# Decoder layers: hyena, cross-attention, quantised FFN, scan, cross-attention, product-key experts

A Trainium2 kernel in raw Bass, and a series of changes to it. Each change is traced through the code, then its result is given.

Six sublayers run in order for two lanes, each lane with its own PSUM tensor, SBUF arena and semaphores. Each engine has its own program, and `in_turn` interleaves the two lanes by stage number when the instructions are emitted. In `experts`, the tensor engine writes key scores, the scalar engine copies them to `SIM`, the vector and scalar engines add key pairs into five slots of `WH`, and the vector engine keeps the sums that reach a threshold set from the eighth largest. PSUM banks 0 and 1 gather the transposed weights, while banks 2 and 3 form a ring whose entries are numbered by `RING`. `ring_full` and `ring_free` count ring entries filled and drained, and `wh_ready`, `wh_used` and `hw_ready` order the weights.

## The inputs

The reference program's inputs, by name, type and shape:

~~~text
x: float32 [4, 512, 128]
ctx_1024: float32 [4, 77, 128]
mask_BxSxS2_ik1: int32 [4, 512, 77]
L0_attn_w_in: float32 [128, 384]
L0_attn_b_in: float32 [384]
L0_attn_w_conv: float32 [384, 1, 3]
L0_attn_b_conv: float32 [384]
L0_attn_w1: float32 [3, 64]
L0_attn_b1: float32 [64]
L0_attn_w2: float32 [64, 64]
L0_attn_b2: float32 [64]
L0_attn_w3: float32 [64, 128]
L0_attn_filt_bias: float32 [128]
L0_attn_w_out: float32 [128, 128]
L0_attn_b_out: float32 [128]
L0_xattn_gamma: float32 [128]
L0_xattn_beta: float32 [128]
L0_ffn_w1: float32 [512, 128]
L0_ffn_b1: float32 [512]
L0_ffn_w2: float32 [128, 512]
L0_ffn_b2: float32 [128]
L1_attn_W_in: float32 [128, 512]
L1_attn_W_delta: float32 [256, 256]
L1_attn_b_delta: float32 [256]
L1_attn_W_B: float32 [256, 16]
L1_attn_W_C: float32 [256, 16]
L1_attn_A_log: float32 [256, 16]
L1_attn_D_param: float32 [256]
L1_attn_W_out: float32 [256, 128]
L1_xattn_Wq: float32 [128, 16, 64]
L1_xattn_Wk: float32 [128, 16, 64]
L1_xattn_Wv: float32 [128, 16, 64]
L1_xattn_Wo: float32 [16, 64, 128]
L1_xattn_bo: float32 [128]
L1_xattn_gq: float32 [64]
L1_xattn_gk: float32 [64]
L1_ffn_w_q: float32 [2048, 128]
L1_ffn_keys: float32 [8, 32, 2, 128]
L1_ffn_expert_down: float32 [1024, 128]
L1_ffn_expert_up: float32 [1024, 128]
L1_ffn_norm_w: float32 [128]
~~~

## The kernel

This version passes the check below. Parts that the changes do not touch are left out, as marked.

~~~python
from contextlib import ExitStack
import numpy as np
import concourse.bass as bass
from concourse import mybir
ALU = mybir.AluOpType
ACT = mybir.ActivationFunctionType
AX = mybir.AxisListType
F32 = mybir.dt.float32
BF16 = mybir.dt.bfloat16
I32 = mybir.dt.int32
P = 128
MASKED = -9000000000000000.0
ROUND = 12582912.0
def spread(ap, axis, n):
    dims = [list(d) for d in ap.ap]
    dims.insert(axis, [0, n])
    return bass.AP(ap.tensor, ap.offset, dims)
class Signals:
    def __init__(self, eng, step=None):
        self.eng, self.step, self.steps, self.seen = eng, step, 0, {}
    def next(self, sem, n=1):
        key = sem.name if hasattr(sem, "name") else str(sem)
        self.seen[key] = self.seen.get(key, 0) + n
        self.eng.wait_ge(sem, self.seen[key])
    def link(self, instruction):
        self.steps += 1
        instruction.then_inc(self.step, 1)
        self.eng.wait_ge(self.step, self.steps)
def decoder(nc, x, ctx_1024, mask_BxSxS2_ik1, L0_attn_w_in, L0_attn_b_in, L0_attn_w_conv,
# ... lines 30 to 36 left out
    B, S, D = x.shape
    C = ctx_1024.shape[1]
    NB = S // P
    FW = L0_attn_w2.shape[0]
    F = L0_ffn_w1.shape[0]
    FK = F // P
    DI = L1_attn_W_delta.shape[0]
    DJ = DI // P
    NS = L1_attn_W_B.shape[1]
    H, E = L1_xattn_Wq.shape[1:]
    HP = H * E // P
    PH, NK = L1_ffn_keys.shape[:2]
    NE = L1_ffn_expert_down.shape[0]
    EB = NE // P
    TOP = 8
    CANDIDATES = [(0, 1, 8), (1, 4, 4), (4, 8, 1)]
    NC = sum((i1 - i0) * nj for i0, i1, nj in CANDIDATES)
    LANES = 2
    LAG = 0
    WB = 5
    GB = 3
    POOL_LANE = 0
    PE_PAIRS = ()
    PE_HEADS = tuple(h + a for h in PE_PAIRS for a in range(2))
    ACT_HEADS = (4, 7)
    SLACK = -2.0 ** -20
    assert D == P and DJ == 2 and NE == NK * NK and 3 * 2 * NS <= P and F <= 512
    h_pad = nc.dram_tensor("h_pad", (3 * P,), F32, kind="Internal").ap()
    with ExitStack() as ctx:
        def sb(name, shape, dt=F32):
            return ctx.enter_context(nc.sbuf_tensor(name, shape, dt))
        def sem(name):
            return ctx.enter_context(nc.semaphore(name))
        def lanes(make, name, *a):
            return [make(f"{name}{s}", *a) for s in range(LANES)]
        PS = [ctx.enter_context(nc.psum_tensor(f"ps{s}", [P, 4, 512], F32)) for s in range(LANES)]
        ident = sb("ident", [P, P])
        ident_bf = sb("ident_bf", [P, P], BF16)
        ones = sb("ones", [P, P])
        pair_pick = sb("pair_pick", [P, HP, H])
        minus_half = sb("minus_half", [P, 64])
        row_pick = sb("row_pick", [96, 2 * NS, P], BF16)
        key_pick = sb("key_pick", [P, NK, NK])
        w_in = sb("w_in", [P, 2, P])
        conv_w = sb("conv_w", [P, 3, 3])
        conv_b = sb("conv_b", [P, 3])
        in_b = sb("in_b", [P, 3])
        f_w1 = sb("f_w1", [3, FW])
        f_b1 = sb("f_b1", [FW, 1])
# ... lines 86 to 130 left out
        X = lanes(sb, "x", [P, NB, P])
        R = lanes(sb, "r", [P, NB, P])
        R2 = lanes(sb, "r2", [P, NB, P])
        XT = lanes(sb, "xT", [P, S])
        CT = lanes(sb, "c", [C, P])
        CTT = lanes(sb, "cT", [P, C])
        MK = lanes(sb, "mask", [P, NB, C], I32)
        BNS = lanes(sb, "bns", [P, NB, 6])
        MV = lanes(sb, "mv", [P, NB, 2])
        VE = lanes(sb, "ve", [P, 64])
        RS = lanes(sb, "rs", [P, 64])
        ST = lanes(sb, "st", [P, 6, NB])
        WORDS = 14300
        mem = lanes(sb, "mem", [P, WORDS])
        def carve(arena, sizes):
            at, pieces = 0, {}
            for name, (rows, shape, dt) in sizes.items():
                n = int(np.prod(shape))
                words = n if dt is not BF16 else n // 2
                piece = arena[0:rows, at:at + words]
                if dt is BF16:
                    piece = piece.bitcast(BF16)
                if len(shape) > 1:
                    axes = "abcd"[:len(shape)]
                    piece = piece.rearrange(f"p ({' '.join(axes)}) -> p {' '.join(axes)}",
                                            **dict(zip(axes[1:], shape[1:])))
                pieces[name] = piece
                at += words
            assert at <= arena.shape[1], (at, arena.shape)
            return pieces
        def per_lane(**sizes):
            made = [carve(mem[s], sizes) for s in range(LANES)]
            return [[m[name] for m in made] for name in sizes]
# ... lines 164 to 167 left out
        _, LG, LE, PT = per_lane(
# ... lines 169 to 177 left out
        _, CSB = per_lane(front=(P, (7 * DJ * S + S // 2,), F32), csb=(P, (S,), F32))
        _, dA = per_lane(front=(P, (3 * DJ * S,), F32), da=(P, (2, DJ, S), F32))
        AT, SC, MX, RD = per_lane(
            at=(C, (2, 2, S), F32), sc=(P, (GB, 2, NB, C), F32), mx=(P, (2, NB), F32), rd=(P, (GB, 2, NB), F32))
        squares_end = HP * S + S
        assert squares_end >= 4 * S + GB * (2 * NB * C + 2 * NB) + 2 * NB
        _, AQ, KT, VW = per_lane(
            front=(P, (squares_end,), F32), aq=(P, (HP, S), F32), kt=(P, (HP, C), F32), vw=(C, (H, P), F32))
        KN, KQ = per_lane(kn=(C, (H, E), F32), kq=(C, (H, E), F32))
        QSQ, = per_lane(qsq=(P, (HP, S), F32))
        _, SSQ = per_lane(front=(P, (HP * S,), F32), ssq=(H, (S,), F32))
        SIM, OS, SUMS, T8, TT, TH, WH, GT, HWT, SIMT = per_lane(
            sim=(P, (NB, 2 * PH * NK), F32), os=(P, (NB, P), F32), sums=(P, (PH, NC), F32),
            t8=(P, (2, PH, TOP), F32), tt=(P, (PH, TOP), F32), th=(P, (PH,), F32),
            wh=(P, (WB, NE), F32), gt=(P, (EB, S), F32), hwT=(P, (EB, P), F32),
            simT=(P, (2, PH // 2, P), F32))
        prep = carve(mem[0], dict(q1_w=(P, (FK, P), F32), q2_w=(P, (F,), F32), q_t=(P, (F,), F32),
                                  p_q=(P, (2 * PH, P), F32), p_keys=(P, (2, 2, P), F32),
                                  p_keysT=(P, (4, P), F32), p_down=(P, (EB, P), F32), a_v=(P, (H * E,), F32),
                                  a_vT=(P, (HP, P), F32), a_o=(P, (HP, P), F32),
                                  q1_n=(P, (FK, P), BF16), q2_n=(P, (F,), BF16),
                                  taps=(P, (2 * P,), F32)))
# ... lines 200 to 220 left out
        def column(ap):
            return ap.rearrange("(p o) -> p o", o=1)
        def row(ap):
            return ap.rearrange("(o p) -> o p", o=1)
        def down(ap, n=P):
            return bass.AP(ap.tensor, ap.offset, [[0, n], *[list(d) for d in ap.ap]])
# ... lines 227 to 272 left out
        ALL_LOADED = 16 * len(loads)
        ALL_LATE = 16 * len(late_loads)
        with nc.Block() as block:
            @block.sync
            def _(sp):
                with nc.allow_non_contiguous_dma("small vectors down the partitions"):
                    for to, of in loads[0::2]:
                        sp.dma_start(to, of).then_inc(p_load, 16)
                    for to, of in late_loads:
                        sp.dma_start(to, of).then_inc(p_late, 16)
                sp.wait_ge(p_hrow, 1)
                sp.dma_start(row(h_pad), f_row[:]).then_inc(p_toe, 16)
                sp.wait_ge(p_toe, 16)
                sp.dma_start(taps[:], bass.AP(h_pad.tensor, 0, [[1, P], [1, 2 * P]])).then_inc(p_toe, 16)
            @block.gpsimd
            def _(pool):
# ... lines 289 to 293 left out
                                               fill=1.0, base=0, pattern=[[-1, P]], channel_multiplier=1))
                w.link(nc.gpsimd.memset(row_pick[:], 0.0))
                for g in range(3):
                    w.link(nc.gpsimd.affine_select(
                        out=row_pick[:], in_=row_pick[:], compare_op=ALU.not_equal, fill=1.0,
                        base=-2 * NS * g, pattern=[[-1, 2 * NS], [0, P]], channel_multiplier=1))
                w.link(nc.gpsimd.memset(key_pick[:], 0.0))
                for q in range(4):
                    w.link(nc.gpsimd.affine_select(
                        out=key_pick[:], in_=key_pick[:], compare_op=ALU.not_equal, fill=1.0, base=-q * NK,
                        pattern=([[0, NK], [-1, NK]] if q % 2 else [[-1, NK], [0, NK]]), channel_multiplier=1))
                w.link(nc.gpsimd.memset(pair_pick[:], 0.0))
                for j in range(HP):
                    nc.gpsimd.memset(pair_pick[0:E, j, 2 * j:2 * j + 1], 1.0)
                    nc.gpsimd.memset(pair_pick[E:2 * E, j, 2 * j + 1:2 * j + 2], 1.0)
                w.link(nc.gpsimd.memset(f_t[:], 0.0))
                for s in range(LANES):
                    w.link(nc.gpsimd.memset(VE[s][:], 1.0))
                nc.gpsimd.memset(f_row[:], 0.0).then_inc(p_const, 1)
            @block.tensor
            def _(pe):
                w = Signals(pe)
                pe.wait_ge(p_load, ALL_LOADED)
                pe.wait_ge(p_const, 1)
                pe.matmul(PS[0][0:FW, 0, 0:1], f_w1[:], f_t[:], start=True, stop=True).then_inc(p_pe, 1)
                pe.wait_ge(p_dve, 1)
                pe.matmul(PS[0][0:FW, 0, 1:2], f_w2[:], f_h1[:], start=True, stop=True).then_inc(p_pe, 1)
                pe.wait_ge(p_dve, 2)
                pe.matmul(PS[0][0:1, 0, 128:256], f_h2[:], f_w3[:, :], start=True, stop=True).then_inc(p_pe, 1)
                pe.wait_ge(p_dve, 3)
                pe.matmul(PS[0][:, 1, 0:2], ones[:], q_abs[:], start=True, stop=True).then_inc(p_pe, 1)
                for n in range(4):
                    mm = pe.transpose(PS[0][:, 2, n * P:(n + 1) * P], p_keys[:, n // 2, n % 2, :], ident[:])
# ... lines 327 to 357 left out
            @block.scalar
            def _(act):
                w = Signals(act, p_step_act)
                with nc.allow_non_contiguous_dma("small vectors down the partitions"):
                    for to, of in loads[1::2]:
                        act.dma_start(to, of).then_inc(p_load, 16)
                act.wait_ge(p_load, ALL_LOADED)
                act.wait_ge(p_const, 1)
                for n in range(2):
                    act.wait_ge(p_step_dve, n + 1)
                    nc.scalar.activation(f_e[:], f_z[:], ACT.Tanh, scale=0.5).then_inc(p_act, 1)
                w.link(nc.scalar.activation(f_decay[:], fb_row[:], ACT.Abs))
                nc.scalar.activation(f_decay[:], f_decay[:], ACT.Exp, scale=-0.0).then_inc(p_act, 1)
                nc.scalar.activation(m_aexp[:], m_alog[:], ACT.Exp).then_inc(p_act, 1)
                act.wait_ge(p_pe, 5)
                nc.scalar.activation(p_keysT[:].rearrange("p a b -> p (a b)"), PS[0][:, 2, :], ACT.Copy)\
                    .then_inc(p_act, 1)
                act.wait_ge(p_pe, 6)
                nc.scalar.activation(p_downT[:].rearrange("p (a b) -> p a b", a=2), PS[1][:, 0:2, :], ACT.Copy)\
                    .then_inc(p_act, 1)
                act.wait_ge(p_pe, 7)
                nc.scalar.activation(p_m[:], PS[0][:, 3, :], ACT.Copy)
                act.wait_ge(p_pe, 8)
                nc.scalar.activation(q1T[:], PS[1][:, 2, :].bitcast(BF16)[:, 0:F], ACT.Copy)
                nc.scalar.activation(q2T[:].rearrange("p a b -> p (a b)"),
                                     PS[1][:, 3, :].bitcast(BF16)[:, 0:F], ACT.Copy).then_inc(p_act, 1)
                act.wait_ge(p_pe, 9)
                nc.scalar.activation(a_vT[:].rearrange("p (a b) c -> p a (b c)", a=2), PS[1][:, 0:2, :], ACT.Copy)\
                    .then_inc(p_act, 1)
                act.wait_ge(p_pe, 10)
                for a in range(2):
                    for b in range(2):
                        nc.scalar.activation(a_vo[:, 8 * b:8 * b + 8, :].rearrange("p (j a) d -> p a j d", a=2)[:, a],
                                             PS[a][:, 2 + b, :].rearrange("p (j d) -> p j d", d=P), ACT.Copy)
            @block.vector
            def _(dve):
                w = Signals(dve, p_step_dve)
                dve.wait_ge(p_load, ALL_LOADED)
                dve.wait_ge(p_const, 1)
                for n, (b, h) in enumerate([(f_b1, f_h1), (f_b2, f_h2)]):
                    dve.wait_ge(p_pe, n + 1)
                    w.link(nc.vector.tensor_tensor(f_z[:], PS[0][0:FW, 0, n:n + 1], b[:], ALU.add))
                    dve.wait_ge(p_act, n + 1)
                    nc.vector.scalar_tensor_tensor(out=h[:], in0=f_e[:], scalar=1.0, in1=f_z[:],
                                                   op0=ALU.add, op1=ALU.mult)
                    dve.drain()
                    nc.vector.tensor_scalar(h[:], h[:], 0.5, None, ALU.mult).then_inc(p_dve, 1)
                nc.vector.tensor_copy(ident_bf[:], ident[:])
                nc.vector.tensor_reduce(q_abs[:, 0:1], q1_w[:].rearrange("p a b -> p (a b)"), AX.X, ALU.add,
                                        apply_absolute_value=True)
                nc.vector.tensor_reduce(q_abs[:, 1:2], q2_w[:], AX.X, ALU.add,
                                        apply_absolute_value=True).then_inc(p_dve, 1)
                dve.wait_ge(p_pe, 3)
                dve.wait_ge(p_act, 3)
                nc.vector.tensor_tensor(f_row[:, P:2 * P], PS[0][0:1, 0, 128:256][:, ::-1],
                                        f_decay[:, ::-1], ALU.mult).then_inc(p_hrow, 1)
                dve.wait_ge(p_pe, 4)
                w.link(nc.vector.tensor_scalar(q_clip[:], PS[0][:, 1, 0:2], 1.0 / (F * D), 1e-5,
                                               ALU.mult, ALU.max))
# ... lines 417 to 426 left out
                w.link(nc.vector.tensor_tensor(a_g[:], a_gq[:], a_gk[:], ALU.mult))
                w.link(nc.vector.tensor_scalar(a_g[:], a_g[:], float(E) ** -0.5, None, ALU.mult))
                dve.wait_ge(p_act, 4)
                nc.vector.tensor_scalar(m_A[:], m_aexp[:], -1.0, None, ALU.mult)
                dve.wait_ge(p_toe, 32)
                nc.vector.tensor_copy(toe[:], taps[:, ::-1])
        ring_order = [(3, "keys", 0, 0)]
        for k in range(NB):
            ring_order += [(8.8 + 20 * k + h + 0.01 * (2 * half + a), "sum", k, 2 * (h + a) + half)
                           for h in PE_PAIRS for half in range(2) for a in range(2)]
            if k == 0:
                ring_order += [(10.65 + e, "in", k, e) for e in range(EB)]
            else:
                ring_order += [(9.9 + 20 * k, "out", k - 1, 0)]
            if k + 1 < NB:
                ring_order += [(17.7 + 20 * k, "keys", k + 1, 0)]
        ring_order = sorted(ring_order) + [(90, "out", NB - 1, 0)]
        RING = {entry[1:]: n for n, entry in enumerate(ring_order)}
        def ring_bank(n):
            return 2 + n % 2
        def in_turn(program):
            runs = [program(s) for s in range(LANES)]
            stage = [next(r) for r in runs]
            while any(n is not None for n in stage):
                s = min((n + LAG * s, s) for s, n in enumerate(stage) if n is not None)[1]
                stage[s] = next(runs[s], None)
        def merged(*runs):
            stage = [next(r, None) for r in runs]
            while any(n is not None for n in stage):
                n, i = min((n, i) for i, n in enumerate(stage) if n is not None)
                yield n
                stage[i] = next(runs[i], None)
        def sublayers(phases):
            def program(s):
                for n, phase in enumerate(phases):
                    for stage in phase(s):
                        yield 100 * n + stage
            return program
# ... lines 465 to 487 left out
        def pe_program(block):
            @block.tensor
            def _(pe):
                w = Signals(pe)
                def G(n, s):
                    return sg[n][s]
                def turn(s, of, bank):
                    for k in range(NB):
                        mm = pe.transpose(PS[s][:, bank, k * P:(k + 1) * P], of[:, k, :], ident[:])
                    mm.then_inc(G("turned", s), 1)
                def hyena(s):
# ... lines 499 to 502 left out
                    pe.wait_ge(G("ctx_loaded", s), 16)
                    pe.transpose(ps[:, 3, 0:C], CT[s][:], ident[0:C, 0:C]).then_inc(G("turned", s), 1)
                    yield 1
                    w.next(G("xT_ready", s))
# ... lines 507 to 601 left out
                    def broadcast(row_n, bank, ready):
                        pe.matmul(ps[:, bank, :], row_pick[:, row_n, :], BCS[s][:], start=True, stop=True)\
                            .then_inc(G(ready, s), 1)
# ... lines 605 to 632 left out
                def cross1(s):
# ... lines 634 to 637 left out
                    for j in range(2):
                        pe.matmul(ps[0:C, 1 + j, :], CTT[s][:], a_k[:, j * 512:(j + 1) * 512],
                                  start=True, stop=True).then_inc(G("k_ready", s), 1)
                    def values(n):
                        pe.matmul(ps[0:C, (3, 0)[n % 2], :], CTT[s][:],
                                  a_vo[:, 4 * n:4 * n + 4, :].rearrange("p h d -> p (h d)"), start=True, stop=True)\
                            .then_inc(G("v_ready", s), 1)
# ... lines 645 to 659 left out
                    def squares(j):
                        w.next(G("qsq_ready", s))
                        return pe.matmul(ps[0:H, 3, :], pair_pick[:, j, :], QSQ[s][:, j, :],
                                         start=(j == 0), stop=(j == HP - 1))
# ... lines 664 to 684 left out
                    def scores(j):
                        if j >= 1:
                            w.next(G("s_drained", s))
                        for k in range(NB):
                            for a in range(2):
                                mm = pe.matmul(ps[:, a, k * C:(k + 1) * C],
                                               AQ[s][a * E:(a + 1) * E, j, k * P:(k + 1) * P],
                                               KT[s][a * E:(a + 1) * E, j, :], start=True, stop=True)
                        mm.then_inc(G("s_ready", s), 1)
                    def weights_turned(j, a):
                        if a == 0:
                            w.next(G("pn_ready", s))
                        if j or a:
                            w.next(G("wT_ready", s))
                        for k in range(NB):
                            mm = pe.transpose(ps[0:C, 2, k * P:(k + 1) * P], SC[s][:, j % GB, a, k, :], ident[:])
                        mm.then_inc(G("turned", s), 1)
                    def attended(j, a):
                        return pe.matmul(ps[:, 3, :], VW[s][:, 2 * j + a, :], AT[s][:, j % 2, a, :],
                                         start=(j == 0 and a == 0), stop=(j == HP - 1 and a == 1))
# ... lines 705 to 729 left out
                def experts(s):
# ... lines 731 to 737 left out
                    for k in range(NB):
                        pe.matmul(ps[:, k, :], XT[s][:, k * P:(k + 1) * P], p_m[:], start=True, stop=True)\
                            .then_inc(G("sim_ready", s), 1)
                    def ring(*entry):
                        n = RING[entry]
                        if n >= 2:
                            pe.wait_ge(G("ring_free", s), n - 1)
                        return ring_bank(n)
                    def keys_turned(k):
                        b = ring("keys", k, 0)
                        for q in range(PH // 2):
                            mm = pe.transpose(ps[:, b, q * P:(q + 1) * P], SIM[s][:, k, q * P:(q + 1) * P], ident[:])
                        mm.then_inc(G("ring_full", s), 1)
                    def key_sums(k, h, half):
                        rows = slice(h % 2 * 2 * NK, (h % 2 + 1) * 2 * NK)
                        pe.wait_ge(G("ring_free", s), RING["keys", k, 0] + 1)
                        pe.matmul(ps[:, ring("sum", k, 2 * h + half), :], SIMT[s][rows, k % 2, h // 2, :],
                                  key_pick[rows, half * (NK // 2):(half + 1) * (NK // 2), :]
                                  .rearrange("p i j -> p (i j)"), start=True, stop=True)\
                            .then_inc(G("ring_full", s), 1)
                    def expert_inputs(e):
                        pe.matmul(ps[:, ring("in", 0, e), :], p_downT[:, e * P:(e + 1) * P], XT[s][:], start=True, stop=True)\
                            .then_inc(G("ring_full", s), 1)
                    def outputs(k):
                        w.next(G("hw_ready", s))
                        b = ring("out", k, 0)
                        for e in range(EB):
                            mm = pe.matmul(ps[:, b, 0:P], HWT[s][:, e, :], p_up[:, e, :],
                                           start=(e == 0), stop=(e == EB - 1))
                        mm.then_inc(G("ring_full", s), 1)
                    def sums():
                        for k in range(NB):
                            for h in PE_PAIRS:
                                for half in range(2):
                                    for a in range(2):
                                        yield 8.8 + 20 * k + h + 0.01 * (2 * half + a)
                                        key_sums(k, h + a, half)
                    def others():
                        for e in range(EB):
                            yield 10.65 + e
                            expert_inputs(e)
                        for k in range(NB):
                            if k + 1 < NB:
                                yield 17.7 + 20 * k
                                keys_turned(k + 1)
                            yield 9.9 + 20 * (k + 1)
                            outputs(k)
                    def weights():
                        for k in range(NB):
                            for h in range(PH):
                                yield 10.6 + 20 * k + h
                                w.next(G("wh_ready", s))
                                if h == 0 and k >= 1:
                                    pe.wait_ge(G("hw_ready", s), k)
                                for e in range(EB):
                                    mm = pe.matmul(ps[:, e // 4, (e % 4) * P:(e % 4 + 1) * P],
                                                   WH[s][:, (k * PH + h) % WB, e * P:(e + 1) * P], ident[:],
                                                   start=(h == 0 and e % 4 == 0), stop=(h == PH - 1 and e % 4 == 3),
                                                   is_transpose=True, skip_group_check=True)
                                mm.then_inc(G("wh_used", s), 1)
                    yield 3
                    w.next(G("sim_sb", s), NB)
                    keys_turned(0)
                    yield from merged(sums(), others(), weights())
                in_turn(sublayers([hyena, cross0, bitffn, scan, cross1, experts]))
        def act_program(block):
            @block.scalar
            def _(act):
                w = Signals(act, act_step)
                def G(n, s):
                    return sg[n][s]
                def copy(to, of, signal=None, **kw):
                    ins = nc.scalar.activation(to, of, ACT.Copy, **kw)
                    if signal is not None:
                        ins.then_inc(signal, 1)
                    return ins
                def turned(s, to, of, ready, **kw):
                    w.next(G("turned", s))
                    copy(to, of, G(ready, s), **kw)
# ... lines 817 to 831 left out
                def cross0(s):
                    ps = PS[s]
                    yield 0
                    turned(s, XT[s][:], ps[:, 0, :], "xT_ready")
                    yield 1
                    w.next(G("l_ready", s))
                    nc.scalar.activation(LE[s][:], LG[s][:], ACT.Exp).then_inc(G("p_ready", s), 1)
                    yield 2
                    turned(s, PT[s][:], ps[0:C, 2, :], "pT_ready")
# ... lines 841 to 854 left out
                def scan(s):
                    ps = PS[s]
                    act.wait_ge(p_late, ALL_LATE)
                    yield 0
                    turned(s, XT[s][:], ps[:, 0, :], "xT_ready")
# ... lines 860 to 918 left out
                    def exponentials(j):
                        w.next(G("l_ready", s))
                        nc.scalar.activation(SC[s][:, j % GB].rearrange("p a b c -> p (a b c)"),
                                             SC[s][:, j % GB].rearrange("p a b c -> p (a b c)"), ACT.Exp)\
                            .then_inc(G("p_ready", s), 1)
# ... lines 924 to 935 left out
                def experts(s):
# ... lines 937 to 940 left out
                    for k in range(NB):
                        w.next(G("sim_ready", s))
                        copy(SIM[s][:, k, :], ps[:, k, :], G("sim_sb", s))
                    def ring(*entry):
                        n = RING[entry]
                        act.wait_ge(G("ring_full", s), n + 1)
                        return ps[:, ring_bank(n), :]
                    def keys_turned(k):
                        of = ring("keys", k, 0)
                        nc.scalar.activation(SIMT[s][:, k % 2].rearrange("p a b -> p (a b)"), of, ACT.Copy)\
                            .then_inc(G("ring_free", s), 1)
                    def key_sums(k, h, half):
                        n = k * PH + h
                        if n >= WB:
                            act.wait_ge(G("wh_used", s), n - WB + 1)
                        of = ring("sum", k, 2 * h + half)
                        copy(WH[s][:, n % WB, half * (NE // 2):(half + 1) * (NE // 2)], of, G("ring_free", s))
                    def own_sums():
                        for k in range(NB):
                            sims = SIM[s][:, k, :].rearrange("p (h a n) -> p a h n", a=2, h=PH)
                            for h in ACT_HEADS:
                                n = k * PH + h
                                for quarter in range(4):
                                    yield 6.5 + 20 * k + h + 0.9 * quarter
                                    if n >= WB and quarter == 0:
                                        act.wait_ge(G("wh_used", s), n - WB + 1)
                                    for i in range(quarter * NK // 4, (quarter + 1) * NK // 4):
                                        ins = nc.scalar.activation(WH[s][:, n % WB, i * NK:(i + 1) * NK],
                                                                   sims[:, 1, h, :], ACT.Identity,
                                                                   bias=sims[:, 0, h, i:i + 1])
                                ins.then_inc(G("asum_ready", s), 1)
                    def expert_inputs(e):
                        of = ring("in", 0, e)
                        nc.scalar.activation(GT[s][:, e, :], of, ACT.Gelu).then_inc(G("ring_free", s), 1)
                    def outputs(k):
                        of = ring("out", k, 0)
                        copy(OS[s][:, k, :], of[:, 0:P], G("ring_free", s))
                    def sums():
                        for k in range(NB):
                            for h in PE_PAIRS:
                                for half in range(2):
                                    for a in range(2):
                                        yield 8.8 + 20 * k + h + 0.01 * (2 * half + a)
                                        key_sums(k, h + a, half)
                    def others():
                        for e in range(EB):
                            yield 10.65 + e
                            expert_inputs(e)
                        for k in range(NB):
                            if k + 1 < NB:
                                yield 17.7 + 20 * k
                                keys_turned(k + 1)
                            yield 9.9 + 20 * (k + 1)
                            outputs(k)
                    yield 3
                    keys_turned(0)
                    yield from merged(sums(), others(), own_sums())
                in_turn(sublayers([hyena, cross0, bitffn, scan, cross1, experts]))
        def dve_program(block):
            @block.vector
            def _(dve):
                w = Signals(dve, dve_step)
                def G(n, s):
                    return sg[n][s]
                def statistics(s, of, eps):
                    for k in range(NB):
                        ins = nc.vector.bn_stats(BNS[s][:, k, :], of[:, k, :])
                    w.link(ins)
                    for k in range(NB):
                        ins = nc.vector.bn_aggr(MV[s][:, k, :], BNS[s][:, k, :])
                    w.link(ins)
                    nc.vector.tensor_scalar(VE[s][:, 0:NB], MV[s][:, :, 1], eps, None, ALU.add)\
                        .then_inc(G("var_ready", s), 1)
                def normalised(s, of, to):
                    w.next(G("rstd_ready", s))
                    for k in range(NB):
                        ins = nc.vector.tensor_scalar(to[:, k, :], of[:, k, :], MV[s][:, k, 0:1],
                                                      RS[s][:, k:k + 1], ALU.subtract, ALU.mult)
                    return ins
                def residual(s, of, bias):
                    w.link(nc.vector.tensor_tensor(R[s][:], of, X[s][:], ALU.add))
                    if bias is not None:
                        w.link(nc.vector.tensor_tensor(R[s][:], R[s][:], spread(bias[:], 1, NB), ALU.add))
                    statistics(s, R[s], 1e-5)
                def new_x(s):
                    normalised(s, R[s], X[s]).then_inc(G("x_ready", s), 1)
                    w.next(G("x_ready", s))
                def bank(s, n):
                    return PS[s][:, n, :].rearrange("p (k d) -> p k d", k=NB)
                def hyena(s):
                    ps = PS[s]
                    yield 1
                    dve.wait_ge(G("x_loaded", s), 16)
                    for j, c in enumerate((0, 2)):
                        w.next(G("conv0", s))
# ... lines 1036 to 1043 left out
                    w.next(G("v1_ready", s))
                    dve.wait_ge(G("mask_loaded", s), 16)
                    nc.vector.tensor_scalar(PEN[s][:], MK[s][:], 0, MASKED, ALU.is_equal, ALU.mult)
                    yield 3
# ... lines 1048 to 1052 left out
                    yield 4
                    dve.wait_ge(p_late, ALL_LATE)
                    w.next(G("o_ready", s))
                    residual(s, bank(s, 1), b_out)
# ... lines 1057 to 1082 left out
                def mean_squares(s, source, n):
                    nc.vector.tensor_scalar(VE[s][:, 0:NB], source, 1.0 / n, 1e-6, ALU.mult, ALU.add)\
                        .then_inc(G("var_ready", s), 1)
                def quantise_scales(s, deq):
                    w.next(G("rstd_ready", s))
                    w.link(nc.vector.tensor_tensor(ST[s][:, 1, :], ST[s][:, 0, :], RS[s][:, 0:NB], ALU.mult))
                    w.link(nc.vector.tensor_scalar(ST[s][:, 1, :], ST[s][:, 1, :], 1e-5, None, ALU.max))
                    w.link(nc.vector.reciprocal(ST[s][:, 3, :], ST[s][:, 1, :]))
                    nc.vector.tensor_scalar(ST[s][:, 5, :], ST[s][:, 1, :], deq, None, ALU.mult)
                    w.link(nc.vector.tensor_scalar(ST[s][:, 3, :], ST[s][:, 3, :], 127.0, None, ALU.mult))
# ... lines 1093 to 1206 left out
                def cross1(s):
# ... lines 1208 to 1230 left out
                    def logits(j):
                        raw = ps[:, 0:2, 0:NB * C].rearrange("p a (k c) -> p a k c", c=C)
                        to = SC[s][:, j % GB]
                        w.next(G("s_ready", s))
                        nc.vector.tensor_reduce(MX[s][:], raw, AX.X, ALU.max).then_inc(G("own_done", s), 1)
                        yield 0.1
                        w.next(G("own_done", s))
# ... lines 1238 to 1247 left out
                    def probabilities(j):
                        p, rd = SC[s][:, j % GB], RD[s][:, j % GB]
                        w.next(G("p_ready", s))
                        nc.vector.tensor_reduce(rd, p, AX.X, ALU.add).then_inc(G("own_done", s), 1)
                        yield 0.1
                        w.next(G("own_done", s))
                        nc.vector.reciprocal(rd, rd).then_inc(G("own_done", s), 1)
                        yield 0.2
                        w.next(G("own_done", s))
                        nc.vector.tensor_tensor(p, p, spread(rd, 3, C), ALU.mult).then_inc(G("pn_ready", s), 1)
                    def staged(stage, steps):
                        yield stage
                        for n in steps:
                            yield stage + n
# ... lines 1262 to 1271 left out
                def experts(s):
# ... lines 1273 to 1282 left out
                    def weighted(k):
                        dve.wait_ge(G("wh_used", s), (k + 1) * PH)
                        if k >= 1:
                            dve.wait_ge(G("ring_free", s), RING["out", k - 1, 0] + 1)
                        else:
                            dve.wait_ge(G("ring_free", s), RING["in", 0, EB - 1] + 1)
                        nc.vector.tensor_tensor(
                            HWT[s], ps[:, 0:2, :].rearrange("p a (b c) -> p (a b) c", c=P),
                            GT[s][:, :, k * P:(k + 1) * P], ALU.mult).then_inc(G("hw_ready", s), 1)
                    def best_keys(k):
                        w.next(G("sim_sb", s))
                        sims = SIM[s][:, k, :].rearrange("p (h a n) -> p a h n", a=2, h=PH)
                        for a in range(2):
                            for h in range(PH):
                                ins = nc.vector.max(T8[s][:, a, h, :], sims[:, a, h, :])
                        ins.then_inc(G("own_done", s), 1)
                    def thresholds(k):
# ... lines 1300 to 1303 left out
                            ins = nc.vector.tensor_tensor(
                                SUMS[s][:, :, c:c + n].rearrange("p h (i j) -> p h i j", j=nj),
                                spread(T8[s][:, 0, :, i0:i1], 3, nj), spread(T8[s][:, 1, :, 0:nj], 2, i1 - i0),
                                ALU.add)
                            c += n
                        w.link(ins)
                        nc.vector.tensor_reduce(TH[s][:], T8[s][:].rearrange("p a h r -> p h a r"), AX.XY, ALU.max,
                                                apply_absolute_value=True)
                        for h in range(PH):
                            ins = nc.vector.max(TT[s][:, h, :], SUMS[s][:, h, :])
                        w.link(ins)
                        w.link(nc.vector.scalar_tensor_tensor(out=TH[s][:], in0=TH[s][:], scalar=SLACK,
                                                              in1=TT[s][:, :, TOP - 1], op0=ALU.mult, op1=ALU.add))
                        w.link(nc.vector.tensor_scalar(TH[s][:], TH[s][:], 0.0, None, ALU.max))
                    def sums():
                        for k in range(NB):
                            sims = SIM[s][:, k, :].rearrange("p (h a n) -> p a h n", a=2, h=PH)
                            for h in range(PH):
                                if h not in PE_HEADS and h not in ACT_HEADS:
                                    n = k * PH + h
                                    yield (17.95 + 20 * (k - 1) if h == 0 and k >= 1 else 10 + 20 * k + h)
                                    if n >= WB:
                                        dve.wait_ge(G("wh_used", s), n - WB + 1)
                                    nc.vector.tensor_tensor(
                                        WH[s][:, n % WB, :].rearrange("p (i j) -> p i j", i=NK),
                                        spread(sims[:, 0, h, :], 2, NK), spread(sims[:, 1, h, :], 1, NK), ALU.add)\
                                        .then_inc(G("own_done", s), 1)
                    def weights():
                        for k in range(NB):
                            for h in range(PH):
                                wh = WH[s][:, (k * PH + h) % WB, :]
                                yield 10.5 + 20 * k + h
                                if h in PE_HEADS:
                                    dve.wait_ge(G("ring_free", s), RING["sum", k, 2 * h + 1] + 1)
                                elif h in ACT_HEADS:
                                    w.next(G("asum_ready", s))
                                else:
                                    w.next(G("own_done", s))
                                nc.vector.scalar_tensor_tensor(
                                    out=wh, in0=wh, scalar=TH[s][:, h:h + 1], in1=wh,
                                    op0=ALU.is_ge, op1=ALU.mult).then_inc(G("wh_ready", s), 1)
                            if k + 1 < NB:
                                yield 17.9 + 20 * k
                                best_keys(k + 1)
                                yield 17.92 + 20 * k
                                thresholds(k + 1)
                            yield 18 + 20 * k
                            weighted(k)
# ... lines 1352 to 1356 left out
                    yield 94
                    dve.wait_ge(G("ring_free", s), RING["out", NB - 1, 0] + 1)
                    residual(s, OS[s][:], None)
                    yield 95
                    new_x(s)
                in_turn(sublayers([hyena, cross0, bitffn, scan, cross1, experts]))
        def pool_program(block):
            @block.gpsimd
            def _(pool):
                w = Signals(pool)
                def rsqrt(s, rows, n, i=0):
                    if i == 0:
                        w.next(sg["var_ready"][s])
                    nc.gpsimd.tensor_tensor(RS[s][0:rows, i * n:(i + 1) * n], VE[s][0:rows, i * n:(i + 1) * n],
                                            minus_half[0:rows, 0:n], ALU.pow)\
                        .then_inc(sg["rstd_ready"][s], 1)
# ... lines 1373 to 1402 left out
_INS = ['x', 'ctx_1024', 'mask_BxSxS2_ik1', 'L0_attn_w_in', 'L0_attn_b_in', 'L0_attn_w_conv',
# ... lines 1404 to 1410 left out
def kernel(**inputs):
# ... lines 1412 to 1417 left out
    for name in _INS:
        a = _np.ascontiguousarray(inputs[name])
        arrays[f"in_{name}_dram"] = a
        args.append(nc.dram_tensor(f"in_{name}_dram", a.shape, _mybir.dt.from_np(a.dtype), kind="ExternalInput").ap())
    args.append(nc.dram_tensor("out_0_dram", inputs["x"].shape, F32, kind="ExternalOutput").ap())
# ... lines 1423 to 1426 left out
~~~

## The check

Each version is built for the chip and then run in the instruction-level simulator with its race detector on. The run must end, and the outputs must be finite and agree with the reference within bounds. A version can fail by a data race (a PSUM bank conflict among them), a semaphore race, a deadlock, NaN or inf, wrong values, a read of memory that it has not written, or a refusal by the build. The simulator fills memory that was never written with NaN and refuses most reads of bytes that still belong to an earlier tile.

## Change 1, to the kernel above

~~~diff
--- before.py
+++ after.py
@@ -1307,14 +1307,10 @@
                                 ALU.add)
                             c += n
                         w.link(ins)
-                        nc.vector.tensor_reduce(TH[s][:], T8[s][:].rearrange("p a h r -> p h a r"), AX.XY, ALU.max,
-                                                apply_absolute_value=True)
                         for h in range(PH):
                             ins = nc.vector.max(TT[s][:, h, :], SUMS[s][:, h, :])
                         w.link(ins)
-                        w.link(nc.vector.scalar_tensor_tensor(out=TH[s][:], in0=TH[s][:], scalar=SLACK,
-                                                              in1=TT[s][:, :, TOP - 1], op0=ALU.mult, op1=ALU.add))
-                        w.link(nc.vector.tensor_scalar(TH[s][:], TH[s][:], 0.0, None, ALU.max))
+                        w.link(nc.vector.tensor_scalar(TH[s][:], TT[s][:, :, TOP - 1], 0.0, None, ALU.max))
                     def sums():
                         for k in range(NB):
                             sims = SIM[s][:, k, :].rearrange("p (h a n) -> p a h n", a=2, h=PH)
~~~

The change computes TH as the last of the TOP values in TT clamped at zero, dropping the tensor_reduce over T8 and the SLACK term. Two things are to be checked: whether the tensor_scalar that writes TH reads a completed TT, and whether the sums in WH, from the vector and scalar engines, equal those in SUMS bit for bit where is_ge meets the threshold.

Eight `nc.vector.max` instructions write `TT`, one per head, and `w.link(ins)` attaches a step increment to the eighth and awaits it. The PSUM page of the Trainium skill states that the vector engine's queue is strict FIFO, and the kernel above already reads `TT` behind this one wait, so the other seven lie behind it too. The `tensor_scalar` then reads `TT[s][:, :, TOP - 1]`, and its own `w.link` finishes `TH` before `weights()` uses it as a scalar. The removed `tensor_reduce` fed only the removed SLACK step.

`T8` holds values selected from `SIM`, and `SUMS` adds them with fp32 `ALU.add`; the 24 candidates include every pair that can rank among the top eight. `PE_HEADS` is empty, so no sum in `WH` comes from a matmul. Six heads use the same vector add on the same operands. Heads 4 and 7 use `ACT.Identity` with a bias: scale and bias form one multiply-add with a single rounding, and with scale 1 that is the fp32 sum, which an identity segment returns unchanged. The eighth value equals its entry in `WH`, so `ALU.is_ge` keeps it without a margin.

Verdict: it passes the check.

Result: the version passed the check.

## Change 2, to the kernel above

~~~diff
--- before.py
+++ after.py
@@ -777,9 +777,6 @@
                             yield 10.65 + e
                             expert_inputs(e)
                         for k in range(NB):
-                            if k + 1 < NB:
-                                yield 17.7 + 20 * k
-                                keys_turned(k + 1)
                             yield 9.9 + 20 * (k + 1)
                             outputs(k)
                     def weights():
@@ -797,8 +794,7 @@
                                 mm.then_inc(G("wh_used", s), 1)
                     yield 3
                     w.next(G("sim_sb", s), NB)
-                    keys_turned(0)
-                    yield from merged(sums(), others(), weights())
+                    yield from merged(others(), weights())
                 in_turn(sublayers([hyena, cross0, bitffn, scan, cross1, experts]))
         def act_program(block):
             @block.scalar
~~~

The change removes the tensor engine's calls of keys_turned and its sums() from the merge, leaving ring_order and the scalar and vector programs as they were. Two things are to be checked: whether ring_full reaches the n + 1 that each scalar ring() call awaits, and whether the ring_bank(n) the scalar engine reads for each entry holds that entry's data.

`ring_order` still numbers "keys" 0 as 0, the eight "in" entries as 1 to 8, "keys" 1 as 9 and "out" 0 as 10. On the tensor engine the first `ring_full` increment now comes from `expert_inputs(0)`, so "in" entry n raises the count only to n, while the scalar engine still awaits n + 1. Scalar `keys_turned(0)` passes on the increment of "in" 0, the drain of "in" 0 on that of "in" 1, and so on. After "in" 7, `ring_full` is 8; the scalar engine has drained "keys" 0 and "in" 0 to 6, so `ring_free` is 8. Its drain of "in" 7 awaits 9.

The ninth increment belongs to `outputs(0)`, which first awaits `hw_ready` from `weighted(0)`. That awaits `RING["in", 0, EB - 1] + 1` = 9 releases, and the ninth release is the drain of "in" 7. The three engines wait on one another.

As for the banks, entry 0 reads bank 2, which holds block 2's old scores, into `SIMT`, which nothing called reads. Entries 1 to 7 match their banks. The circle is what stops the run.

Verdict: it deadlocks.

Result: the version deadlocked.

~~~text
DeadlockException: Deadlock detected!
simulate(): machine quiescent with 20 timeline(s) still parked — deadlock:
  core 0 I-1531: parked on SemWait { wait: SyncWait { sync_type: semaphore, id: 223, ant_name: Some("hw_ready0"), wait_mode: sem_ge_imm, wait_value: Some(1), wait_reg: None }, receive_overhead_ns: 12 }
  core 0 I-2672: parked on SemWait { wait: SyncWait { sync_type: semaphore, id: 241, ant_name: Some("ring_full0"), wait_mode: sem_ge_imm, wait_value: Some(9), wait_reg: None }, receive_overhead_ns: 8 }
  core 0 I-2674: parked on DeviceAcquire { device: Engine { engine: Activation, component: WAIT_STAGE }, role: OTHER, parts: DeviceParts { mask: 65535, mode: 0 } }
  core 0 I-2676: parked on DeviceAcquire { device: Engine { engine: Activation, component: WAIT_STAGE }, role: OTHER, parts: DeviceParts { mask: 65535, mode: 0 } }
[cut]
~~~

## Change 3, to the kernel above

~~~diff
--- before.py
+++ after.py
@@ -987,14 +987,11 @@
                             yield 10.65 + e
                             expert_inputs(e)
                         for k in range(NB):
-                            if k + 1 < NB:
-                                yield 17.7 + 20 * k
-                                keys_turned(k + 1)
                             yield 9.9 + 20 * (k + 1)
                             outputs(k)
                     yield 3
-                    keys_turned(0)
-                    yield from merged(sums(), others(), own_sums())
+                    w.next(G("sim_sb", s), NB)
+                    yield from merged(others(), own_sums())
                 in_turn(sublayers([hyena, cross0, bitffn, scan, cross1, experts]))
         def dve_program(block):
             @block.vector
~~~

The change removes the scalar engine's calls of keys_turned and its sums() from the merge, and puts a sim_sb wait ahead of others() and own_sums(). Two things are to be checked: whether the sim_sb wait orders the reads of SIM in own_sums() after its writes, and whether ring_free reaches the counts that the tensor and vector engines take from RING.

Each of the four copies into `SIM` raises `sim_sb` on completion, and the scalar engine's `w.next(G("sim_sb", s), NB)` awaits all four. `own_sums()` starts after it, so its reads of `SIM` are ordered.

`RING` still numbers "keys" 0 as 0, the "in" entries as 1 to 8, "keys" 1 as 9 and "out" 0 as 10. The tensor engine still fills the "keys" entries, but the scalar engine no longer drains them, so draining "in" entry n brings `ring_free` to n rather than n + 1. The tensor engine gets through: entry 8 awaits 7 releases, and `keys_turned(1)`, entry 9, awaits 8, which the eight "in" drains supply. `ring_full` is then 10 and `ring_free` is 8.

`weighted(0)` on the vector engine awaits `RING["in", 0, EB - 1] + 1` = 9 releases. The ninth can come only from the scalar engine's next ring call, `outputs(0)`, which awaits `ring_full` at 10 + 1 = 11. The eleventh fill is the tensor engine's `outputs(0)`, which awaits the first `hw_ready`, raised by `weighted(0)`. Each of the three waits for another, and none can move.

Verdict: it deadlocks.

Result: the version deadlocked.

~~~text
DeadlockException: Deadlock detected!
simulate(): machine quiescent with 20 timeline(s) still parked — deadlock:
  core 0 I-1549: parked on SemWait { wait: SyncWait { sync_type: semaphore, id: 223, ant_name: Some("hw_ready0"), wait_mode: sem_ge_imm, wait_value: Some(1), wait_reg: None }, receive_overhead_ns: 12 }
  core 0 I-2712: parked on SemWait { wait: SyncWait { sync_type: semaphore, id: 241, ant_name: Some("ring_full0"), wait_mode: sem_ge_imm, wait_value: Some(11), wait_reg: None }, receive_overhead_ns: 8 }
  core 0 I-2714: parked on DeviceAcquire { device: Engine { engine: Activation, component: WAIT_STAGE }, role: OTHER, parts: DeviceParts { mask: 65535, mode: 0 } }
  core 0 I-2716: parked on DeviceAcquire { device: Engine { engine: Activation, component: WAIT_STAGE }, role: OTHER, parts: DeviceParts { mask: 65535, mode: 0 } }
[cut]
~~~
